# A change to a kernel

A Trainium2 kernel in raw Bass. Each change is traced through the code before it is run; then its result is given, and at the end why.

## The inputs

From the reference program:

~~~python
kernel_name = 'mk_decoder_postln_d1_seqx_r4_c6f8db'
~~~

The reference program's inputs, by name, type and shape:

~~~text
x: float32 [1, 2048, 256]
ctx_1024: float32 [1, 1601, 256]
L0_attn_Wq: float32 [256, 1024]
L0_attn_Wkv: float32 [256, 2048]
L0_attn_Wout: float32 [1024, 256]
L0_attn_b_out: float32 [256]
L0_attn_pos_emb: float32 [64, 64]
L0_xattn_Wq: float32 [256, 256]
L0_xattn_bq: float32 [256]
L0_xattn_Wk: float32 [256, 256]
L0_xattn_bk: float32 [256]
L0_xattn_Wv: float32 [256, 256]
L0_xattn_bv: float32 [256]
L0_xattn_Wo: float32 [256, 256]
L0_xattn_bo: float32 [256]
L0_ffn_U1: float32 [256, 64]
L0_ffn_V1: float32 [64, 1024]
L0_ffn_b1: float32 [1024]
L0_ffn_U2: float32 [1024, 64]
L0_ffn_V2: float32 [64, 256]
L0_ffn_b2: float32 [256]
~~~

## The kernel

This version passes the check below. Parts that the changes do not touch are left out, as marked.

~~~python
import concourse.bass as bass
from concourse import mybir
from contextlib import ExitStack
F32 = mybir.dt.float32
F32R = mybir.dt.float32r
I16 = mybir.dt.int16
I32 = mybir.dt.int32
ALU = mybir.AluOpType
ACT = mybir.ActivationFunctionType
AX = mybir.AxisListType
N, D = 2048, 256
H, C, T = 16, 64, 64
P = 128
NT = N // P
DC = D // P
BANK = 512
PAIRS = NT // 2
G = H * PAIRS
STEP = N // PAIRS
W = 176
BITS = 7
VW = C + 1
# ... lines 23 to 29 stand in the diff
LATE_SLOTS = 10
WINDOW0, WINDOW1 = 3, 6
FIRST = 4
LASTP = G - PAIRS
LASTV = G - NT
M = 1601
MT = (M + P - 1) // P
MR = M - (MT - 1) * P
MB = [(b * BANK, min(BANK, M - b * BANK)) for b in range((M + BANK - 1) // BANK)]
EARLY = 5
def wait_apart(eng, sem, value, waited):
    eng.wait_ge(sem, value)
    eng.sem_inc(waited, 1)
def slots_before(g, late):
    if late:
        return SLOTS0 + SLOTS * LASTP + LATE_SLOTS * (g - LASTP)
    return SLOTS0 + SLOTS * g
class Slots:
    def __init__(self, first=False, proj=True):
        self.turn0 = 0
        self.last = [1, 2, 3, 4]
        at = 6 if first else 5
        self.qk, self.values = at, at + 1
        at += 2 if proj else 0
# ... lines 54 to 62 stand in the diff
    def take(c, n):
        at[0] += c * n
        return flat[:, at[0] - c * n:at[0]].rearrange("p (c n) -> p c n", n=n)
# ... lines 66 to 75 left out
def attention(nc, A):
    x, Wq, Wkv, pos = A["x"], A["L0_attn_Wq"], A["L0_attn_Wkv"], A["L0_attn_pos_emb"]
    ident, attn, satmin, started, waited = A["ident"], A["attn"], A["satmin"], A["ident_ready"], A["waited"]
    with ExitStack() as ctx:
        def sb(name, shape, dt=F32):
            return ctx.enter_context(nc.sbuf_tensor(name, shape, dt))
        def pb(name, shape, dt=F32):
            return ctx.enter_context(nc.psum_tensor(name, shape, dt))
        def sem(name):
# ... lines 85 to 102 stand in the diff
        tanh = sb("tanh", [P, 2, W])
        twoP = sb("twoP", [P, 2, W])
        cut = sb("cut", [P, 2, W])
        rnd = sb("rnd", [P, 2, W])
        flo = rnd
        frac = cut
        dist = sb("dist", [P, 2, W], I16)
        mask = sb("mask", [P, BITS, 2, W], I16)
        z = sb("z", [P, 2, 2, W])
        prod = sb("prod", [P, 2, W])
        corr = prod
        ones = sb("ones", [P, W])
        twos = sb("twos", [P, W])
        ramp = sb("ramp", [P, 2, W])
        posx = cut[:, 0, 0:T]
# ... lines 118 to 121 left out
        Sc = pb("Sc", [P, 4 * BANK])
        near = pb("near", [P, BANK])
        ring = [pb(f"ring{i}", [P, BANK]) for i in range(2)]
        out = pb("out", [P, BANK])
        xs = probs[:, :, :].rearrange("p a (t d) -> p (a t) d", d=D)
        near_win = near[:, 0:2 * (W + T)].rearrange("p (i w) -> p i w", w=W + T)[:, :, 0:W]
        near_E = near[:, 0:2 * (W + T)].rearrange("p (i w) -> p i w", w=W + T)[:, :, W:W + T]
        x_in = [sem(f"x_in{j}") for j in range(NT // 4)]
# ... lines 130 to 135 stand in the diff
        dve_consts = sem("dve_consts")
        ramped = sem("ramped")
        tabled = sem("tabled")
        slot_full = sem("slot_full")
        slot_out = sem("slot_out")
        near_full = sem("near_full")
# ... lines 142 to 151 left out
        scanned = sem("scanned")
        shifted = sem("shifted")
        prod_done = sem("prod_done")
# ... lines 155 to 163 stand in the diff
                 + [f"mask {b}" for b in reversed(range(BITS))]
                 + [f"shift {b}" for b in reversed(range(1, BITS))]
                 + ["fractions", "slopes", "last shift"])
        CH = len(CHAIN)
        @block.sync
        def _(sp):
            for j in range(NT // 4):
                sp.dma_start(xs[:, 4 * j:4 * j + 4, :],
                             x[0, 4 * j * P:4 * (j + 1) * P, :].rearrange("(t p) d -> p t d", p=P))\
# ... lines 173 to 189 stand in the diff
                    sp.dma_start(wv[:, :, :],
                                 Wkv[:, bass.ds((h + 1) // 2 * 2 * C + H * C, 2 * C)]
                                 .rearrange("(c p) n -> p c n", p=P)).then_inc(w_in, 16)
            def load_tile(g):
                sp.dma_start(xv[:, :, :], xT[:, :, bass.ds((g % NT) * P, P)]).then_inc(xv_in, 16)
# ... lines 195 to 258 stand in the diff
            pool.wait_ge(consts, 1)
            nc.gpsimd.iota(rampi[:, :, :], [[0, 2], [-2, W]], base=2 * (W - 1),
                           channel_multiplier=0).then_inc(consts, 1)
            for half in range(2):
                pool.wait_ge(consts, 2 + half)
# ... lines 264 to 293 stand in the diff
                                     ring[1][:, 0:4 * C].rearrange("p (t e c) -> p t e c", c=C, e=2),
                                     ACT.Copy).then_inc(slot_out, 1)
            def values(g, base, k):
                act.wait_ge(slot_full, base + k + 1)
                nc.scalar.activation(V[:, bass.ds((g // NT + 1) % 2 * 2, 2), g % NT, 0:C],
                                     ring[k % 2][:, 0:2 * C].rearrange("p (e c) -> p e c", c=C),
                                     ACT.Copy).then_inc(slot_out, 1)
            def near_tanh(c):
                act.wait_ge(near_full, c + 1)
                nc.scalar.activation(tanh[:, :, :],
                                     near_win, ACT.Tanh, scale=0.5).then_inc(near_out, 1)
# ... lines 305 to 311 stand in the diff
                    near_table(0)
                if s == WINDOW1:
                    act.wait_ge(scanned, 2)
                    near_tanh(1)
            def transposed(u, base, slots):
                for s in range(4):
                    k = slots[s]
                    act.wait_ge(slot_full, base + k + 1)
                    nc.scalar.activation(probsT[:, u, 4 * s:4 * s + 4, :],
                                         ring[k % 2][:, :].rearrange("p (t q) -> p t q", q=P),
                                         ACT.Copy).then_inc(slot_out, 1)
            def scale(g, u, base, k):
# ... lines 324 to 326 left out
                nc.scalar.activation(attn[:, t * 2 + u, bass.ds(h * C, C)], ring[k % 2][:, 0:C], ACT.Copy,
                                     scale=rsum[:, u:u + 1]).then_inc(slot_out, 1)
            def empty_halves(g, u):
                act.wait_ge(out_full, g * 2 + u + 1)
                nc.scalar.activation(halves[:, u, :], out[:, 0:P], ACT.Copy).then_inc(halves_out, 1)
            def exps(g, u):
                act.wait_ge(bias_ready, g * 2 + u + 1)
                for half in range(2):
# ... lines 335 to 341 stand in the diff
                    empty_halves(g - 1, 0)
                    scale(g - 1, 0, base, at.turn0)
                    transposed(1, base, at.last)
                if near:
                    act.wait_ge(corr_done, g + 1)
                    near_table(g + 1)
                exps(g, 0)
# ... lines 349 to 355 stand in the diff
                    scale(g - 1, 1, base, at.turn1)
                transposed(0, base, at.now)
                if far:
# ... lines 359 to 377 stand in the diff
            transposed(1, base, at.last)
            empty_halves(G - 1, 1)
            scale(G - 1, 1, base, 5)
        @block.tensor
        def _(pe):
            pe.wait_ge(started, 2)
            for s in range(8):
# ... lines 385 to 387 left out
                for j in range(4):
                    last = nc.tensor.transpose(ring[s % 2][:, j * P:(j + 1) * P],
# ... lines 390 to 402 stand in the diff
            def project_values(s, base, k, ahead=False):
                if not ahead:
                    pe.wait_ge(xv_in, (s - PAIRS) * 16 + 16)
                pe.wait_ge(slot_out, base + k - 1)
                for i in range(2 if ahead else 1):
                    for c in range(DC):
                        tile = xT[:, c, (2 * s + i) * P:(2 * s + i + 1) * P] if ahead else xv[:, c, :]
                        last = nc.tensor.matmul(ring[k % 2][:, i * 2 * C:(i + 1) * 2 * C],
                                                tile, wv[:, c, :],
# ... lines 412 to 440 stand in the diff
                pe.wait_ge(slot_out, base + k - 1)
                for j in range(4):
                    last = nc.tensor.transpose(ring[k % 2][:, j * P:(j + 1) * P],
                                               probs[:, u, (4 * s + j) * P:(4 * s + j + 1) * P], ident[:, :])
                last.then_inc(slot_full, 1)
            def outputs(g, u, base, slots, empty=True, tiles=range(NT)):
# ... lines 447 to 449 left out
                    wait_apart(pe, v_in, g // PAIRS * 16 + 16, waited)
                for t in tiles:
# ... lines 452 to 458 stand in the diff
            def turn(g, u, base, k):
                pe.wait_ge(halves_out, g * 2 + u + 1)
# ... lines 461 to 472 stand in the diff
                if not first:
                    wait_apart(pe, exp_done, g * 4, waited)
                logits(par, 0, 1)
                if not first:
                    turn(g - 1, 0, base, at.turn0)
                    for s in range(4):
# ... lines 479 to 486 stand in the diff
                    outputs(g - 1, 1, base, at.last, tiles=range(FIRST, NT))
                wait_apart(pe, exp_done, g * 4 + 1, waited)
# ... lines 489 to 494 stand in the diff
                    transposes(0, base, at.now, s)
                if far:
                    pe.wait_ge(near_out, g * 2 + 4)
# ... lines 498 to 521 stand in the diff
            for s in range(4):
                transposes(1, base, at.last, s)
            outputs(G - 1, 1, base, at.last)
            turn(G - 1, 1, base, 5)
        @block.vector
        def _(dve):
# ... lines 528 to 531 left out
            dve.wait_ge(pos_in, 32)
            nc.vector.tensor_scalar(table[:, :], posx[:, ::-1], cut[:, 0, T - 1:T], float(C) ** 0.5,
# ... lines 534 to 540 stand in the diff
            nc.vector.memset(satmin[:, :], 1e30).then_inc(ramped, 1)
            def after_scan(c, step):
                wait_apart(dve, scanned, c * SC + (SCANS.index(step) + 1), waited)
            def after(c, step):
                wait_apart(dve, shifted, c * CH + (CHAIN.index(step) + 1), waited)
# ... lines 546 to 550 left out
            def round_positions(c):
                after_scan(c, "scan 1")
                nc.vector.tensor_scalar(rnd[:, :, :], twoP[:, :, :], 2.0 * T - 3.0, RND2,
# ... lines 554 to 556 left out
            def scan_floors(c):
                after_scan(c, "round")
                for i in range(2):
                    nc.vector.tensor_tensor_scan(flo[:, i, ::-1], twos[:, :], rnd[:, i, ::-1], RND2 - 2.0,
                                                 ALU.add, ALU.min).then_inc(shifted, 1)
            def distances(c):
                after(c, "floor 1")
                nc.vector.tensor_tensor(dist[:, :, :], ramp[:, :, :], flo[:, :, :],
                                        ALU.subtract).then_inc(shifted, 1)
            def masks(c):
                after(c, "distances")
                for b in reversed(range(BITS)):
                    nc.vector.tensor_scalar(mask[:, b, :, :], dist[:, :, :], 2 << b, None,
                                            ALU.bitwise_and).then_inc(shifted, 1)
            def shift(c, b):
                top = b == BITS - 1
                after(c, f"mask {b}" if top else f"shift {b + 1}")
                if top:
                    wait_apart(dve, near_out, c * 2 + 2, waited)
                k = W - (1 << b)
                nc.vector.copy_predicated(z[:, 0, :, 0:k], mask[:, b, :, 0:k],
                                          z[:, 0, :, 1 << b:W]).then_inc(shifted, 1)
            def clamp(c):
                nc.vector.tensor_scalar(cut[:, :, :], twoP[:, :, :], 2.0 * T - 3.0, 1.0,
                                        ALU.min, ALU.add).then_inc(shifted, 1)
            def fractions(c):
                nc.vector.scalar_tensor_tensor(frac[:, :, :], flo[:, :, :], RND2, cut[:, :, :],
                                               ALU.subtract, ALU.subtract).then_inc(shifted, 1)
            def slopes(c):
                after(c, "shift 1")
                nc.vector.tensor_tensor(z[:, 1, :, 1:W], z[:, 0, :, 0:W - 1], z[:, 0, :, 1:W],
                                        ALU.subtract).then_inc(shifted, 1)
            def last_shift(c):
                after(c, "slopes")
                for i in range(2):
                    last = nc.vector.copy_predicated(
                        z[:, :, i, 1:W - 1], mask[:, 0, i, 1:W - 1].unsqueeze(1).broadcast_to([P, 2, W - 2]),
                        z[:, :, i, 2:W])
                last.then_inc(shifted, 1)
            def corrections(c):
                dve.wait_ge(prod_done, c + 1)
                nc.vector.scalar_tensor_tensor(corr[:, :, 1:W], prod[:, :, 1:W], -0.5, z[:, 0, :, 1:W],
                                               ALU.mult, ALU.add).then_inc(corr_done, 1)
            def half_max(g, u, half):
                dve.wait_ge(bank_full, g * 4 + (u * 2 + half + 1))
# ... lines 602 to 624 left out
            def body(g, late=False, first=False, chain=True, scan=True):
                c = g + 1
                base = slots_before(g, late)
                half_max(g, 0, 0)
                if not first:
                    corrections(g)
                add_window(g, 0)
                if chain:
                    scan_floors(c)
                window_max(g, 0)
                bias(g, 0)
                if chain:
                    distances(c)
                if not first:
                    add_halves(g - 1, 1)
                if chain:
                    clamp(c)
                if not first:
                    invert(g - 1, 1, base)
                if chain:
                    masks(c)
                    shift(c, 6)
                    shift(c, 5)
                half_max(g, 1, 0)
                if chain:
                    shift(c, 4)
                add_window(g, 1)
                if chain:
                    shift(c, 3)
                window_max(g, 1)
                if chain:
                    shift(c, 2)
                bias(g, 1)
                if chain:
                    shift(c, 1)
                    fractions(c)
                    slopes(c)
                add_halves(g, 0)
                if scan:
                    scan_positions(c + 1)
                invert(g, 0, None if first else base + (Slots().turn0 + 1))
                if scan:
                    round_positions(c + 1)
                if chain:
                    last_shift(c)
# ... lines 670 to 693 left out
def general_attention(nc, A):
    x, Wq, Wkv, pos = A["x"], A["L0_attn_Wq"], A["L0_attn_Wkv"], A["L0_attn_pos_emb"]
    ident, attn, satmin, waited = A["ident"], A["attn"], A["satmin"], A["waited"]
    with ExitStack() as ctx:
        def sb(name, shape, dt=F32):
            return ctx.enter_context(nc.sbuf_tensor("all_" + name, shape, dt))
        def pb(name, shape, dt=F32):
            return ctx.enter_context(nc.psum_tensor("all_" + name, shape, dt))
        def sem(name):
            return ctx.enter_context(nc.semaphore("all_" + name))
# ... lines 704 to 714 left out
        q_now = sb("q_now", [C, P])
        posx = sb("posx", [C, T])
        table = sb("table", [C, T])
# ... lines 718 to 724 left out
        probsT = sb("probsT", [P, NT, P])
        nbias = sb("nbias", [P, 1])
        rsum = sb("rsum", [P, 1])
        Sc = pb("Sc", [P, 4 * BANK])
        tab = pb("tab", [P, BANK])
        ring = [pb(f"ring{i}", [P, BANK]) for i in range(2)]
# ... lines 731 to 737 left out
        w_in = sem("w_in")
        xv_in = sem("xv_in")
        consts = sem("consts")
        slot_full = sem("slot_full")
        slot_out = sem("slot_out")
# ... lines 743 to 759 left out
        block = ctx.enter_context(nc.Block())
# ... lines 761 to 764 left out
        def _(sp):
            with sp.If(needed(sp) > 0):
# ... lines 767 to 774 left out
                with sp.Fori(0, H) as h:
                    wait_apart(sp, slot_full, h * HEAD + X_SLOTS, waited)
                    for dst, src, lo in ((wq, Wq, 0), (wk, Wkv, 0), (wv, Wkv, H * C)):
                        sp.dma_start(dst[:, :, :], src[:, bass.ds(h * C + lo, C)]
                                     .rearrange("(c p) n -> p c n", p=P)).then_inc(w_in, 16)
                    for s in range(PAIRS):
                        wait_apart(sp, slot_full, h * HEAD + (X_SLOTS + 2 * (N // BANK) + s), waited)
                        sp.dma_start(xv[:, :, :], xT[:, :, s * 2 * P:(s + 1) * 2 * P]).then_inc(xv_in, 16)
        @block.scalar
        def _(act):
            with act.If(needed(act) > 0):
                def empty(n, par, dst, src, **kw):
                    act.wait_ge(slot_full, n + 1)
                    nc.scalar.activation(dst, src, ACT.Copy, **kw).then_inc(slot_out, 1)
                act.wait_ge(consts, 2)
                for s in range(X_SLOTS):
                    half, c = s // 4, s % 4 // 2
                    at = half * N // 2 + s % 2 * BANK
                    empty(s, s % 2, xT[:, c, at:at + BANK], ring[s % 2][:, :])
                with act.Fori(0, H) as h:
                    base = h * HEAD + X_SLOTS
                    for b in range(N // BANK):
                        empty(base + b, b % 2, qT[:, b * BANK:(b + 1) * BANK], ring[b % 2][0:C, :],
                              scale=C ** -0.5)
# ... lines 799 to 803 left out
                    with act.Fori(0, NT) as t:
                        u = h * NT + t
                        act.wait_ge(slot_out, h * HEAD + t * 4 + (X_SLOTS + PROJ))
                        nc.scalar.activation(q_now[:, :], qT[:, bass.ds(t * P, P)], ACT.Copy).then_inc(q_ready, 1)
                        act.wait_ge(logits_full, u + 1)
                        nc.scalar.activation(probs[:, :], Sc[:, :], ACT.Tanh, scale=0.5).then_inc(tanh_done, 1)
                        nc.scalar.activation(etab[:, :], tab[:, 0:T], ACT.Copy).then_inc(etab_done, 1)
# ... lines 811 to 817 left out
        def _(pe):
            pe.wait_ge(sat_done, 1)
            nc.tensor.transpose(out[0:1, 0:P], satrow[:, 0:1], ident[:, :]).then_inc(sat_turned, 1)
            with pe.If(needed(pe) > 0):
                for s in range(X_SLOTS):
                    half, c = s // 4, s % 4 // 2
                    pe.wait_ge(x_in, 16 * half + 16)
                    if s >= 2:
                        pe.wait_ge(slot_out, s - 1)
                    for j in range(4):
                        lo = (s % 2 * 4 + j) * D + c * P
# ... lines 829 to 831 left out
                pe.wait_ge(consts, 4)
                with pe.Fori(0, H) as h:
# ... lines 834 to 852 left out
                    with pe.Fori(0, NT) as t:
# ... lines 854 to 861 left out
                        for s in range(4):
                            wait_apart(pe, slot_out, h * HEAD + t * 4 + (X_SLOTS + PROJ + s - 1), waited)
                            for j in range(4):
                                lo = (4 * s + j) * P
# ... lines 866 to 929 left out
def cross_and_ffn(nc, A, out):
    with ExitStack() as ctx:
        def sb(name, shape, dt=F32):
            return ctx.enter_context(nc.sbuf_tensor(name, shape, dt))
        def pb(name, shape, dt=F32):
            return ctx.enter_context(nc.psum_tensor(name, shape, dt))
        def sem(name):
            return ctx.enter_context(nc.semaphore(name))
        ident, attn, started, waited = A["ident"], A["attn"], A["ident_ready"], A["waited"]
# ... lines 939 to 960 left out
        at = sb("at", [P, KI * P])
# ... lines 962 to 986 left out
        half = sb("half", [P, 1])
# ... lines 988 to 990 left out
        Sc = pb("Sc2", [P, 4 * BANK])
        ring = [pb(f"ring2{i}", [P, BANK]) for i in range(2)]
# ... lines 993 to 1001 left out
        slot_out = sem("slot_out2")
# ... lines 1003 to 1043 left out
        block = ctx.enter_context(nc.Block())
# ... lines 1045 to 1102 left out
            def body(t, X=True, Z=True):
                s = numbered(NORM, ("X" if X else "") + ("Z" if Z else ""))
                base = at_iteration(NORM, t, 0)
                if Z:
                    inverse_deviation(base + s["x2"], 1)
                    pool.wait_ge(x2_done, t)
                    nc.gpsimd.tensor_tensor(x2b[:, :], x2[:, :], b2[:, :], ALU.add).then_inc(x2b_done, 1)
                if X:
                    input_residual(t + 1)
                    inverse_deviation(base + s["x1"], 0)
                    pool.wait_ge(x1_done, t + 2)
                    nc.gpsimd.tensor_tensor(x1b[:, (t + 1) % 2, :], x1[:, :], bo[:, :], ALU.add)\
                        .then_inc(x1b_done, 1)
                if Z:
                    inverse_deviation(base + s["x3"], 2)
# ... lines 1118 to 1128 left out
        def _(act):
# ... lines 1130 to 1143 left out
            for lo, k in VSLOTS:
                rows = MR if lo + k == MT else P
# ... lines 1146 to 1148 left out
            def body(t, stages):
                s = numbered(ORDER, stages)
                base = at_iteration(ORDER, t, CTX_SLOTS) if stages != "Z" else end_of(ORDER, CTX_SLOTS)
                def out_of(name, dst, src, func=ACT.Copy, **kw):
                    empty(base + s[name], dst, src, func, par=s[name] % 2, **kw)
                def chunks(r):
                    return r[:, 0:DC * P].rearrange("p (c q) -> p c q", q=P)
                def quad(r):
                    return r[:, :].rearrange("p (c q) -> p c q", q=P)
                if "Z" in stages:
                    out_of("cnT", cnT[:, :, :], chunks)
                if "X" in stages:
                    for j in range(2):
                        out_of(f"atT{j}", atT[:, 4 * j:4 * j + 4, :], quad)
                if "Y" in stages:
                    act.wait_ge(bias_ready, t + 1)
                    nc.scalar.activation(pr[:, :], Sc[:, 0:M], ACT.Exp, bias=nbias[:, 0:1]).then_inc(exp_done, 1)
                if "Z" in stages:
                    out_of("x2T", x2T[:, :, :], chunks)
                if "Y" in stages:
                    for j in range(2):
                        out_of(f"prT{j}", prT[:, 4 * j:4 * j + 4, :], quad)
                if "Z" in stages:
                    out_of("pT", pT[0:R, :], lambda r: r[0:R, 0:P])
                if "Y" in stages:
                    out_of("prT2", prT[:, 8:12, :], quad)
                    out_of("prT3", prT[0:MR, 12, :], lambda r: r[0:MR, 0:P])
                if "Z" in stages:
                    for j in range(2):
                        out_of(f"h{j}", hT[:, 4 * j:4 * j + 4, :], quad, ACT.Gelu_apprx_tanh)
                if "X" in stages:
                    out_of("x1T", x1T[:, :, :], chunks)
                if "Z" in stages:
                    out_of("qT", qT[:, :], lambda r: r[0:R, 0:P])
                if "X" in stages:
                    act.wait_ge(slot_full, base + s["QT"] + 1)
                    for c in range(DC):
                        last = nc.scalar.activation(QT[:, c, :], ring[s["QT"] % 2][:, c * P:(c + 1) * P],
                                                    ACT.Identity, bias=bq[:, c:c + 1])
                    last.then_inc(slot_out, 1)
# ... lines 1189 to 1196 left out
        def _(pe):
# ... lines 1198 to 1201 left out
            for c in range(DC):
                for b, (lo, w) in enumerate(MB):
                    if n >= 2:
                        pe.wait_ge(slot_out, n - 1)
                    for j in range((w + P - 1) // P):
                        rows = min(P, w - j * P)
# ... lines 1208 to 1221 left out
            for lo, m in VSLOTS:
                pe.wait_ge(slot_out, n - 1)
                for j in range(m):
                    rows = MR if lo + j == MT - 1 else P
# ... lines 1226 to 1232 left out
            def body(t, stages):
# ... lines 1234 to 1251 left out
                def scores(b):
                    lo, w = MB[b]
# ... lines 1254 to 1257 left out
                def four_transposes(name, src, first, count=4, last_rows=P):
                    r = slot(name)
                    for j in range(count):
                        lo = (first + j) * P
# ... lines 1262 to 1313 left out
                def weighted(tiles):
                    for k in tiles:
                        rows = MR if k == MT - 1 else P
# ... lines 1317 to 1366 left out
        def _(dve):
# ... lines 1368 to 1378 left out
            def body(t, stages):
                X, Y, Z = (q in stages for q in "XYZ")
                s = numbered(NORM, stages)
                last_z = stages == "Z"
                base = end_of(NORM, 0) if last_z else at_iteration(NORM, t, 0)
                if Z:
                    dve.wait_ge(x1b_done, t)
                    norm(base + s["x2"], base + s["x2"], 1, y2, x1b[:, (t + 1) % 2, :], x2, x2_done)
                if Y:
                    dve.wait_ge(s_full, t * 4 + 1)
                    bank_max(0)
                if Z:
                    scaled(base + s["x2"], 1, y2, x2, x2_done)
                if Y:
                    for b in range(1, 4):
                        dve.wait_ge(s_full, t * 4 + (b + 1))
                        bank_max(b)
                    dve.wait_ge(maxed, t * 4 + 4)
                    nc.vector.tensor_reduce(nbias[:, 0:1], mx[:, :], AX.X, ALU.max, negate=True)\
                        .then_inc(bias_ready, 1)
                if X:
                    dve.wait_ge(xb_done, t + 2)
                    norm(base + s["x1"], base + s["x1"], 0, y1, xb[:, :], x1, x1_done)
                    if not (isinstance(t, int) and t < 0):
                        dve.wait_ge(x1b_done, t + 1)
                    scaled(base + s["x1"], 0, y1, x1, x1_done)
                if Y:
                    dve.wait_ge(acc_full, t + 1)
                    nc.vector.reciprocal(rs[:, :], acc[:, D:D + 1]).then_inc(rs_done, 1)
                    dve.wait_ge(rs_done, t + 1)
                    nc.vector.scalar_tensor_tensor(cn[:, :], acc[:, 0:D], rs[:, 0:1], bv[:, :],
                                                   ALU.mult, ALU.add).then_inc(cn_done, 1)
                if Z:
                    dve.wait_ge(x2b_done, t)
                    norm(base + s["x3"], base + s["x3"], 2, y3, x2b[:, :], res, res_done)
                    if not (isinstance(t, int) and t == 1):
                        dve.wait_ge(stored, (t - 1) * 16)
                    scaled(base + s["x3"], 2, y3, res, res_done)
            def bank_max(b):
                lo, w = MB[b]
# ... lines 1419 to 1427 left out
def layer(nc, A, out):
    ctx = ExitStack()
    with ctx:
        def sb(name, shape, dt=F32):
            return ctx.enter_context(nc.sbuf_tensor(name, shape, dt))
        A["attn"] = sb("attn", [P, NT, H * C])
        A["xT"] = sb("xT", [P, DC, N])
        A["ctx_in"] = ctx.enter_context(nc.semaphore("ctx_in"))
        A["ident"] = ident = sb("ident", [P, P])
        A["satmin"] = sb("satmin", [P, 2])
        A["waited"] = ctx.enter_context(nc.semaphore("waited"))
        A["ident_ready"] = ident_ready = ctx.enter_context(nc.semaphore("ident_ready"))
# ... lines 1440 to 1467 left out
~~~

## The check

Each version is built for the chip and then run in the instruction-level simulator with its race detector on. The run must end, and the outputs must be finite and agree with the reference within bounds. A version can fail by a data race, a semaphore race, a deadlock, NaN or inf, wrong values, a read of memory that it has not written, or a refusal by the build. The simulator fills memory that was never written with NaN and refuses most reads of bytes that still belong to an earlier tile.

## Change 1, to the kernel above

~~~diff
--- before.py
+++ after.py
@@ -23,7 +23,7 @@
 RND2 = 1.5 * 2.0 ** 24
 TAIL = N - W
 HALF = N // 2
-QK = HALF + T
+NTAB = N + T
 SATURATED = 2.0 * T - 3.0
 SLOTS0 = 8 + 2 * PAIRS - 6
 SLOTS = 12
@@ -54,9 +54,6 @@
         self.turn1 = at
         at += 0 if first else 1
         self.now = [at, at + 1, at + 2, at + 3]
-def token_tile(ct):
-    bank, i = ct // 4, ct % 4
-    return 2 * (bank // 2 * 4 + bank % 2 + i // 2 * 2) + i % 2
 def early_parts(A):
     flat = A["xT"][:, :, :].rearrange("p c n -> p (c n)")
     at = [0]
@@ -85,18 +82,22 @@
             return ctx.enter_context(nc.semaphore(name))
         xT = A["xT"]
         xv = sb("xv", [P, DC, P])
-        wqk = sb("wqk", [P, DC, 3 * C])
+        wqk = sb("wqk", [P, DC, 2 * C])
         wv = sb("wv", [P, DC, 2 * C])
-        qk = sb("qk", [P, 2, 2, QK])
-        qk_scale = sb("qk_scale", [P, 2])
+        kk = sb("kk", [P, 2, NTAB], F32R)
+        q2 = sb("q2", [P, 2, N], F32R)
+        full = sb("full", [P, STEP])
+        hi = sb("hi", [P, STEP], F32R)
+        lo = sb("lo", [P, STEP], F32R)
+        qk_scale = sb("qk_scale", [P, 1])
         V = sb("V", [P, 4, NT, C])
         V_now = sb("V_now", [P, NT, C])
         halves = sb("halves", [P, 2, P])
         fold = sb("fold", [P, C])
         sums = sb("sums", [P, 2, 2])
         rowsum = sb("rowsum", [P, 2])
-        q_far = sb("q_far", [P, 2 * P])
-        q_now = sb("q_now", [P, 2 * P])
+        q_far = sb("q_far", [P, 2, 2 * P], F32R)
+        q_now = sb("q_now", [P, 2, 2 * P], F32R)
         probs = sb("probs", [P, 2, N])
         probsT = sb("probsT", [P, 2, NT, P])
         table = sb("table", [P, T])
@@ -130,6 +131,9 @@
         pos_in = sem("pos_in")
         w_in = sem("w_in")
         xv_in = sem("xv_in")
+        moved = sem("moved")
+        hi_done = sem("hi_done")
+        lo_done = sem("lo_done")
         far_in = sem("far_in")
         now_in = sem("now_in")
         consts = sem("consts")
@@ -155,9 +159,6 @@
         corr_done = sem("corr_done")
         block = ctx.enter_context(nc.Block())
         UNIT = 3
-        def queries(h, odd, block):
-            half = slice(0, C) if odd else slice(C, P)
-            return qk[half, h % 2, int(odd), bass.ds(block // 2 * STEP, STEP)]
         SCANS = ["scan 0", "scan 1", "round"]
         SC = len(SCANS)
         CHAIN = (["floor 0", "floor 1", "distances", "cut"]
@@ -173,17 +174,27 @@
                     .then_inc(x_in[j], 16)
             for half in range(2):
                 sp.dma_start(cut[half * C:(half + 1) * C, 0, 0:T], pos[:, :]).then_inc(pos_in, 16)
-            def load_far(g, odd):
+            def load_queries(dst, g, landed):
                 h, t = g // PAIRS, g % PAIRS
-                sp.dma_start(q_far[C:P, :], queries(h, odd, t)).then_inc(far_in, 16)
-            def load_now(g, odd):
-                h, t = g // PAIRS, g % PAIRS
-                sp.dma_start(q_now[0:C, :], queries(h, odd, t)).then_inc(now_in, 16)
-                sp.dma_start(q_now[C:P, :], queries(h, odd, t)).then_inc(now_in, 16)
+                at = bass.ds(t * STEP, STEP)
+                for part in range(2):
+                    src = q2[part * C:(part + 1) * C, h % 2, at].bitcast(F32)
+                    for half in range(2):
+                        sp.dma_start(dst[half * C:(half + 1) * C, part, :].bitcast(F32), src).then_inc(landed, 16)
+            def load_far(g):
+                load_queries(q_far, g, far_in)
+            def load_now(g):
+                load_queries(q_now, g, now_in)
+            def move(s):
+                h, b = s // PAIRS, (s + 7) % PAIRS
+                at = bass.ds(b * STEP, STEP)
+                for part, src in enumerate((hi, lo)):
+                    rows = slice(part * C, (part + 1) * C)
+                    sp.dma_start(q2[rows, h % 2, at].bitcast(F32), src[0:C, :].bitcast(F32)).then_inc(moved, 16)
+                    sp.dma_start(kk[rows, h % 2, at].bitcast(F32), src[C:P, :].bitcast(F32)).then_inc(moved, 16)
             def weights(h, values=True):
-                for part in range(2):
-                    sp.dma_start(wqk[:, :, part * 2 * C:part * 2 * C + C],
-                                 Wq[:, bass.ds(h * C, C)].rearrange("(c p) n -> p c n", p=P)).then_inc(w_in, 16)
+                sp.dma_start(wqk[:, :, 0:C],
+                             Wq[:, bass.ds(h * C, C)].rearrange("(c p) n -> p c n", p=P)).then_inc(w_in, 16)
                 sp.dma_start(wqk[:, :, C:2 * C],
                              Wkv[:, bass.ds(h * C, C)].rearrange("(c p) n -> p c n", p=P)).then_inc(w_in, 16)
                 if values:
@@ -195,64 +206,62 @@
             weights(0)
             sp.wait_ge(slot_out, 8)
             load_tile(0)
-            sp.wait_ge(slot_out, 8 + 3)
-            load_far(0, False)
-            load_now(0, False)
-            sp.wait_ge(slot_out, 8 + 5)
-            sp.wait_ge(near_full, 1)
-            load_far(1, True)
+            for s in range(PAIRS):
+                sp.wait_ge(lo_done, s + 1)
+                move(s)
+                if s == 1:
+                    sp.wait_ge(moved, 2 * 64)
+                    load_far(0)
+                    load_now(0)
+                if s == 4:
+                    sp.wait_ge(moved, 5 * 64)
+                    sp.wait_ge(near_full, 1)
+                    load_far(1)
             sp.wait_ge(slot_full, 8 + 2 * PAIRS)
             weights(1)
             def load_values(g):
                 sp.dma_start(V_now[:, :, :], V[:, (g // PAIRS) % 4, :, :]).then_inc(v_in, 16)
             sp.wait_ge(slot_out, 8 + 2 * PAIRS)
             load_values(0)
-            def body(g, odd, late=False, first=False, tile=True, far=True, head=False):
+            def body(g, late=False, first=False, tile=True, far=True, head=False):
                 base = slots_before(g, late)
+                if far:
+                    wait_apart(sp, near_full, g + 2, waited)
+                    wait_apart(sp, moved, (G if late else g + 4) * 64, waited)
+                    load_far(g + 2)
                 if head:
                     wait_apart(sp, out_full, g * 2, waited)
                     load_values(g)
-                if far:
-                    wait_apart(sp, near_full, g + 2, waited)
-                    wait_apart(sp, slot_out, 8 + 2 * PAIRS if first else base - 4, waited)
-                    load_far(g + 2, odd)
                 if tile:
                     wait_apart(sp, slot_full, base + Slots(first).values + 1, waited)
                     load_tile(g + 1)
+                if not late:
+                    wait_apart(sp, lo_done, g + (PAIRS + 1), waited)
+                    move(g + PAIRS)
                 wait_apart(sp, bank_full, g * 4 + 4, waited)
-                load_now(g + 1, not odd)
-            body(0, False, first=True)
-            body(1, True)
-            with sp.Fori(2, PAIRS, 2) as g:
-                body(g, False)
-                body(g + 1, True)
+                load_now(g + 1)
+            body(0, first=True)
+            with sp.Fori(1, PAIRS) as g:
+                body(g)
             weights(2)
             with sp.Fori(1, LASTV // PAIRS - 1) as h:
-                body(h * PAIRS, False, head=True)
-                body(h * PAIRS + 1, True)
-                with sp.Fori(2, PAIRS, 2) as t:
-                    body(h * PAIRS + t, False)
-                    body(h * PAIRS + t + 1, True)
+                body(h * PAIRS, head=True)
+                with sp.Fori(1, PAIRS) as t:
+                    body(h * PAIRS + t)
                 weights(h + 2)
-            body(LASTV - PAIRS, False, head=True)
-            body(LASTV - PAIRS + 1, True)
-            with sp.Fori(LASTV - PAIRS + 2, LASTV, 2) as g:
-                body(g, False)
-                body(g + 1, True)
+            body(LASTV - PAIRS, head=True)
+            with sp.Fori(LASTV - PAIRS + 1, LASTV) as g:
+                body(g)
             weights(H - 1, values=False)
-            body(LASTV, False, tile=False, head=True)
-            body(LASTV + 1, True, tile=False)
-            with sp.Fori(LASTV + 2, LASTP, 2) as g:
-                body(g, False, tile=False)
-                body(g + 1, True, tile=False)
+            body(LASTV, tile=False, head=True)
+            with sp.Fori(LASTV + 1, LASTP) as g:
+                body(g, tile=False)
             sp.wait_ge(slot_full, slots_before(LASTP - 1, False) + Slots().values + 1)
             load_early(sp, A, A["ctx_in"])
-            body(LASTP, False, late=True, tile=False, head=True)
-            body(LASTP + 1, True, late=True, tile=False)
-            with sp.Fori(LASTP + 2, G - 2, 2) as g:
-                body(g, False, late=True, tile=False)
-                body(g + 1, True, late=True, tile=False)
-            body(G - 2, False, late=True, tile=False, far=False)
+            body(LASTP, late=True, tile=False, head=True)
+            with sp.Fori(LASTP + 1, G - 2) as g:
+                body(g, late=True, tile=False)
+            body(G - 2, late=True, tile=False, far=False)
         @block.gpsimd
         def _(pool):
             nc.gpsimd.memset(fold[:, :], 0.0).then_inc(consts, 1)
@@ -264,30 +273,45 @@
                 nc.gpsimd.affine_select(out=fold[:, :], in_=fold[:, :], compare_op=ALU.not_equal, fill=1.0,
                                         base=-half * C, pattern=[[-1, C]], channel_multiplier=1).then_inc(consts, 1)
             pool.wait_ge(consts, 4)
-            for odd in range(2):
-                of_q, of_k = (slice(0, C), slice(C, P)) if odd else (slice(C, P), slice(0, C))
-                nc.gpsimd.memset(qk_scale[of_q, odd:odd + 1], C ** -0.5).then_inc(consts, 1)
-                nc.gpsimd.memset(qk_scale[of_k, odd:odd + 1], 1.0).then_inc(consts, 1)
-            def body(c):
+            nc.gpsimd.memset(qk_scale[0:C, :], C ** -0.5).then_inc(consts, 1)
+            nc.gpsimd.memset(qk_scale[C:P, :], 1.0).then_inc(consts, 1)
+            def remainder(s, beside=None):
+                pool.wait_ge(hi_done, s + 1)
+                if beside is not None:
+                    pool.wait_ge(moved, s * 64)
+                    wait_apart(pool, shifted, beside * CH + (CHAIN.index("shift 5") + 1), waited)
+                elif s:
+                    pool.wait_ge(moved, s * 64)
+                nc.gpsimd.tensor_tensor(lo[:, :], full[:, :], hi[:, :].bitcast(F32),
+                                        ALU.subtract).then_inc(lo_done, 1)
+            def slope_product(c):
                 pool.wait_ge(shifted, c * CH + CH)
                 nc.gpsimd.tensor_tensor(prod[:, :, 1:W], frac[:, :, 1:W], z[:, 1, :, 1:W],
                                         ALU.mult).then_inc(prod_done, 1)
-            with pool.Fori(0, G) as c:
-                body(c)
+            for s in range(PAIRS):
+                remainder(s)
+            slope_product(0)
+            with pool.Fori(0, LASTP) as g:
+                remainder(g + PAIRS, g + 1)
+                slope_product(g + 1)
+            with pool.Fori(LASTP, G - 1) as g:
+                slope_product(g + 1)
         @block.scalar
         def _(act):
             for s in range(8):
                 act.wait_ge(slot_full, s + 1)
                 nc.scalar.activation(xT[:, s % 2, s // 2 * BANK:(s // 2 + 1) * BANK], ring[s % 2][:, :],
                                      ACT.Copy).then_inc(slot_out, 1)
-            act.wait_ge(consts, 8)
+            act.wait_ge(consts, 6)
             act.wait_ge(dve_consts, 3)
-            def project(s, odd, base, k, alone=False):
-                h, b = s // PAIRS, (s + 7) % PAIRS
+            def project(s, base, k, alone=False):
                 act.wait_ge(slot_full, base + k + 1)
-                nc.scalar.activation(qk[:, h % 2, int(odd), bass.ds(b // 2 * STEP, STEP)], ring[k % 2][:, 0:STEP],
-                                     ACT.Copy, scale=qk_scale[:, int(odd):int(odd) + 1])\
+                if not (isinstance(s, int) and s == 0):
+                    act.wait_ge(lo_done, s)
+                    wait_apart(act, moved, s * 64, waited)
+                nc.scalar.activation(full[:, :], ring[k % 2][:, 0:STEP], ACT.Copy, scale=qk_scale[:, :])\
                     .then_inc(slot_out, 2 if alone else 1)
+                nc.scalar.activation(hi[:, :], ring[k % 2][:, 0:STEP], ACT.Copy, scale=qk_scale[:, :]).then_inc(hi_done, 1)
             def first_values(s, base):
                 act.wait_ge(slot_full, base + 2)
                 nc.scalar.activation(V[:, 0:2, bass.ds(s * 2, 2), 0:C].rearrange("p e t c -> p t e c"),
@@ -305,7 +329,7 @@
             def near_table(c):
                 nc.scalar.activation(z[:, 0, :, W - T:W], near_E, ACT.Copy).then_inc(near_out, 1)
             for s in range(PAIRS):
-                project(s, s % 2 == 0, 8 + s * 2, 0)
+                project(s, 8 + s * 2, 0)
                 first_values(s, 8 + s * 2)
                 if s == WINDOW0:
                     near_tanh(0)
@@ -335,7 +359,7 @@
                     cols = slice(half * 2 * BANK, (half + 1) * 2 * BANK)
                     nc.scalar.activation(probs[:, u, cols], Sc[:, cols], ACT.Exp, bias=nbias[:, u:u + 1],
                                          accum_out=sums[:, u, half:half + 1]).then_inc(exp_done, 1)
-            def body(g, odd, late=False, first=False, proj=True, val=True, far=True, near=True):
+            def body(g, late=False, first=False, proj=True, val=True, far=True, near=True):
                 base = slots_before(g, late)
                 at = Slots(first, proj)
                 if not first:
@@ -349,7 +373,7 @@
                 if not first:
                     empty_halves(g - 1, 1)
                 if proj:
-                    project(g + PAIRS, not odd, base, at.qk, alone=not val)
+                    project(g + PAIRS, base, at.qk, alone=not val)
                 if val:
                     values(g, base, at.values)
                 if not first:
@@ -359,19 +383,15 @@
                     act.wait_ge(scanned, g * SC + (SC + 2))
                     near_tanh(g + 2)
                 exps(g, 1)
-            body(0, False, first=True)
-            body(1, True)
-            with act.Fori(2, LASTV, 2) as g:
-                body(g, False)
-                body(g + 1, True)
-            with act.Fori(LASTV, LASTP, 2) as g:
-                body(g, False, val=False)
-                body(g + 1, True, val=False)
-            with act.Fori(LASTP, G - 2, 2) as g:
-                body(g, False, late=True, proj=False, val=False)
-                body(g + 1, True, late=True, proj=False, val=False)
-            body(G - 2, False, late=True, proj=False, val=False, far=False)
-            body(G - 1, True, late=True, proj=False, val=False, far=False, near=False)
+            body(0, first=True)
+            with act.Fori(1, LASTV) as g:
+                body(g)
+            with act.Fori(LASTV, LASTP) as g:
+                body(g, val=False)
+            with act.Fori(LASTP, G - 2) as g:
+                body(g, late=True, proj=False, val=False)
+            body(G - 2, late=True, proj=False, val=False, far=False)
+            body(G - 1, late=True, proj=False, val=False, far=False, near=False)
             base, at = slots_before(G, True), Slots(proj=False)
             empty_halves(G - 1, 0)
             scale(G - 1, 0, base, at.turn0)
@@ -390,13 +410,14 @@
                                                xs[:, s // 2 * 4 + j, s % 2 * P:(s % 2 + 1) * P],
                                                ident[:, :])
                 last.then_inc(slot_full, 1)
-            def project(s, odd, base, k, weights_at, alone=False):
+            def project(s, base, k, weights_at, alone=False):
                 b = (s + 7) % PAIRS
                 pe.wait_ge(w_in, weights_at)
+                if isinstance(s, int) and 0 < s < PAIRS:
+                    pe.wait_ge(hi_done, s)
                 pe.wait_ge(slot_out, base + k - 1)
-                at = 0 if odd else C
                 for c in range(DC):
-                    last = nc.tensor.matmul(ring[k % 2][:, 0:STEP], wqk[:, c, at:at + 2 * C],
+                    last = nc.tensor.matmul(ring[k % 2][:, 0:STEP], wqk[:, c, :],
                                             xT[:, c, bass.ds(b * STEP, STEP)],
                                             start=c == 0, stop=c == DC - 1)
                 last.then_inc(slot_full, 2 if alone else 1)
@@ -412,29 +433,30 @@
                                                 start=c == 0, stop=c == DC - 1)
                 last.then_inc(slot_full, 1)
             def window(c, par):
-                pe.wait_ge(far_in, c * 16 + 16)
+                pe.wait_ge(far_in, c * 64 + 64)
                 for i in range(2):
-                    last = nc.tensor.matmul(near[:, i * (W + T):(i + 1) * (W + T)], q_far[C:P, i * P:(i + 1) * P],
-                                            qk[C:P, par, 1, HALF - W:QK], start=True, stop=True)
+                    for part in range(2):
+                        last = nc.tensor.matmul(near[:, i * (W + T):(i + 1) * (W + T)],
+                                                q_far[:, part, i * P:(i + 1) * P], kk[:, par, TAIL:NTAB],
+                                                start=part == 0, stop=part == 1)
                 last.then_inc(near_full, 1)
             pe.wait_ge(consts, 4)
             pe.wait_ge(slot_out, 8)
             for s in range(PAIRS):
-                project(s, s % 2 == 0, 8 + s * 2, 0, 64)
+                project(s, 8 + s * 2, 0, 48)
                 project_values(s, 8 + s * 2, 1, ahead=True)
                 if s == WINDOW0:
-                    pe.wait_ge(tabled, 2)
+                    pe.wait_ge(tabled, 3)
                     window(0, 0)
                 if s == WINDOW1:
                     pe.wait_ge(near_out, 2)
                     window(1, 0)
             def logits(par, u, half):
-                cols = slice(half * BANK, (half + 1) * BANK)
-                for r in range(2):
-                    rows = slice(r * C, (r + 1) * C)
-                    bank = half * 2 + r
-                    last = nc.tensor.matmul(Sc[:, bank * BANK:(bank + 1) * BANK], q_now[rows, u * P:(u + 1) * P],
-                                            qk[rows, par, r, cols], start=True, stop=True)
+                for bank in (half * 2, half * 2 + 1):
+                    cols = slice(bank * BANK, (bank + 1) * BANK)
+                    for part in range(2):
+                        last = nc.tensor.matmul(Sc[:, cols], q_now[:, part, u * P:(u + 1) * P], kk[:, par, cols],
+                                                start=part == 0, stop=part == 1)
                 last.then_inc(bank_full, 1)
             def transposes(u, base, slots, s):
                 k = slots[s]
@@ -452,7 +474,7 @@
                     if t % 4 == 0:
                         pe.wait_ge(slot_out, base + slots[t // 4] + 1)
                     half = t % 2 * C
-                    last = nc.tensor.matmul(out[half:half + C, 0:P], V_now[:, token_tile(t), :], probsT[:, u, t, :],
+                    last = nc.tensor.matmul(out[half:half + C, 0:P], V_now[:, t, :], probsT[:, u, t, :],
                                             start=t < 2, stop=t >= NT - 2)
                 if tiles[-1] == NT - 1:
                     last.then_inc(out_full, 1)
@@ -461,12 +483,11 @@
                 pe.wait_ge(slot_out, base + k - 1)
                 nc.tensor.matmul(ring[k % 2][:, 0:C], halves[:, u, :], fold[:, :],
                                  start=True, stop=True).then_inc(slot_full, 1)
-            def body(g, odd, par, late=False, first=False, proj=True, val=True, far=True, far_par=None):
+            def body(g, par, late=False, first=False, proj=True, val=True, far=True, far_par=None):
                 base = slots_before(g, late)
                 at = Slots(first, proj)
-                pe.wait_ge(now_in, g * 32 + 32)
-                if first:
-                    pe.wait_ge(slot_out, 8 + 2 * PAIRS)
+                pe.wait_ge(now_in, g * 64 + 64)
+                wait_apart(pe, moved, (g // PAIRS * PAIRS + PAIRS) * 64, waited)
                 if not first:
                     wait_apart(pe, exp_done, g * 4 - 1, waited)
                 logits(par, 0, 0)
@@ -479,8 +500,8 @@
                         transposes(1, base, at.last, s)
                     outputs(g - 1, 1, base, at.last, tiles=range(FIRST))
                 if proj:
-                    weights_at = (g // PAIRS) * 64 + 128 if val else H * 64 - 16
-                    project(g + PAIRS, not odd, base, at.qk, weights_at, alone=not val)
+                    weights_at = (g // PAIRS) * 48 + 96 if val else H * 48 - 16
+                    project(g + PAIRS, base, at.qk, weights_at, alone=not val)
                 if val:
                     project_values(g + PAIRS, base, at.values)
                 if not first:
@@ -489,6 +510,8 @@
                 logits(par, 1, 0)
                 wait_apart(pe, exp_done, g * 4 + 2, waited)
                 logits(par, 1, 1)
+                if proj:
+                    wait_apart(pe, hi_done, g + (PAIRS + 1), waited)
                 if not first:
                     turn(g - 1, 1, base, at.turn1)
                 for s in range(4):
@@ -498,24 +521,23 @@
                     window(g + 2, par if far_par is None else far_par)
                 outputs(g, 0, base, at.now, empty=not first)
             def head(at, par, start=0, **kw):
-                with pe.Fori(start, PAIRS - 2, 2) as t:
-                    body(at + t, False, par, **kw)
-                    body(at + t + 1, True, par, **kw)
+                with pe.Fori(start, PAIRS - 2) as t:
+                    body(at + t, par, **kw)
                 if "late" in kw:
                     return
-                body(at + PAIRS - 2, False, par, far_par=1 - par, **kw)
-                body(at + PAIRS - 1, True, par, far_par=1 - par, **kw)
-            body(0, False, 0, first=True)
-            body(1, True, 0)
-            head(0, 0, start=2)
+                body(at + PAIRS - 2, par, far_par=1 - par, **kw)
+                body(at + PAIRS - 1, par, far_par=1 - par, **kw)
+            pe.wait_ge(hi_done, PAIRS)
+            body(0, 0, first=True)
+            head(0, 0, start=1)
             with pe.Fori(1, H - 3, 2) as h:
                 head(h * PAIRS, 1)
                 head(h * PAIRS + PAIRS, 0)
             head(LASTV - PAIRS, 1)
             head(LASTV, 0, val=False)
             head(LASTP, 1, late=True, proj=False, val=False)
-            body(G - 2, False, 1, late=True, proj=False, val=False, far=False)
-            body(G - 1, True, 1, late=True, proj=False, val=False, far=False)
+            body(G - 2, 1, late=True, proj=False, val=False, far=False)
+            body(G - 1, 1, late=True, proj=False, val=False, far=False)
             base, at = slots_before(G, True), Slots(proj=False)
             pe.wait_ge(exp_done, 4 * G)
             turn(G - 1, 0, base, at.turn0)
@@ -534,7 +556,12 @@
                                     ALU.subtract, ALU.mult).then_inc(tabled, 1)
             dve.wait_ge(tabled, 1)
             for par in range(2):
-                last = nc.vector.tensor_copy(qk[C:P, par, 1, HALF:QK], table[C:P, :])
+                last = nc.vector.tensor_copy(kk[:, par, N:NTAB], table[:, :])
+            last.then_inc(tabled, 1)
+            dve.wait_ge(tabled, 2)
+            for par in range(2):
+                last = nc.vector.tensor_tensor(kk[C:P, par, N:NTAB], table[C:P, :], kk[C:P, par, N:NTAB].bitcast(F32),
+                                               ALU.subtract)
             last.then_inc(tabled, 1)
             dve.wait_ge(consts, 2)
             nc.vector.tensor_scalar(ramp[:, :, :], rampi[:, :, :], RND2, None, ALU.add).then_inc(ramped, 1)
~~~

### Trace

1. The diff, hunk by hunk.
- `QK` becomes `NTAB = N + T = 2112`; `token_tile` is removed.
- `qk` is split into `kk` [P,2,2112] and `q2` [P,2,2048], both F32R. `full`, `hi`, `lo` [P,256] are new. `wqk` narrows, and `q_far`, `q_now` gain a part dimension.
- Semaphores `moved`, `hi_done`, `lo_done` are new; `queries` is removed.
- SP: `load_queries` (4 DMAs), `move` (4 DMAs), three weight DMAs per head, and a rewritten prologue and loops.
- Pool: two scale memsets, `remainder`, `slope_product`.
- ACT: `project` writes `full` and `hi`; loops step by one.
- PE: K=128 two-part matmuls in `window` and `logits`, `hi_done` and `moved` waits, natural tile order in `outputs`.
- DVE: the table goes into `kk`, and its remainder into rows C:P (`tabled` 3).

2. Space. Growth is kk 16896 + q2 16384 + three times 1024 + 2048 for the query tiles, minus qk 17408, minus 512 for wqk, about 20 KB. The printed tensors together with `attn` (65536) and `xT` (16384) come to about 199,000 bytes per partition. About 208 KiB (212,992) is usable. The few hidden tensors would need about 14,000 bytes to overflow; those visible by use (`nbias`, `rsum`) are small. The margin exceeds 5 KiB.

3. Arithmetic. `wqk[:, :, 0:C]` is Q and C:2C is K, so the ring holds q in partitions 0:64 and k in 64:128. `qk_scale[0:C]` is the C**-0.5 half, which matches. `move` puts hi into rows 0:64 and lo into rows 64:128 of both `q2` and `kk`. `load_queries` copies one part of q into both halves of `dst`. Part 0 therefore gives q_hi·(k_hi+k_lo) and part 1 gives q_lo·(k_hi+k_lo), which is the full product. For the table, rows 0:64 hold the rounded table and rows 64:128 `table - rounded`, the same scheme. Both halves of `table` come from `pos`.

4. Shapes. `TAIL:NTAB` is 1872:2112, 240 columns; two such groups fill 480 of the 512 in `near`. Group i=1 clears bits with `start`, but group 0 has already finished both parts. Each logits bank has its own pair. Token order: `Sc[:, cols]` is now natural, so `V_now[:, t, :]` matches `probsT[:, u, t, :]`. The last 176 columns were tokens 1872 to 2047 before and still are.

5. Operand rules. Does any DMA cast? Every F32R side is `.bitcast(F32)`, so the HWDGE copies do not cast. The Pool subtraction has only SBUF operands. The DVE remainder has both inputs starting at partition 64, one quadrant, and its in-place operand uses identical addresses. `dve.wait_ge(tabled, 2)` orders it after the copies. Whether the builder wants another mark on DMA-written F32R matmul operands, the Trainium skill does not say.

6. Ring reuse. `slot_out` rises after the `full` activation, while the `hi` activation still reads the ring. Can PE overwrite the bank? In the prologue all projects use ring 0; project(s+1) waits `hi_done` s+1. Before body 0, `pe.wait_ge(hi_done, PAIRS)`. In a normal body qk=5 and values=6 use different banks; turn1=7 is the next ring-1 user, and `wait_apart(pe, hi_done, g + (PAIRS + 1))` stands before it. In the first body qk=6 and the next ring-0 use is slot 8, again after the wait. With `alone`, nothing lies between. No conflict remains.

7. `full`, `hi`, `lo` reuse. ACT project(s) waits `lo_done` s, so Pool has read full and hi of s-1, and `moved` s*64, so the DMAs have read hi. Pool remainder(s) waits `hi_done` s+1 and `moved` s*64 before writing lo. `hi_done` also covers `full`, because ScalarE is strict FIFO and the hi activation is later. SP waits `lo_done` s+1 before move(s).

8. Semaphore counts of in-flight DMAs. The skill's DMA page warns that two DMAs sharing a semaphore can fill each other's count. Move s is issued only after lo_done s+1, which follows moved ≥ s*64, so all earlier moves have fully landed. Thresholds are multiples of 64 and cover whole groups. `load_far(g+2)` follows window(g+1), which waited for all of the previous far load; `load_now(g+1)` follows all logits of g. Those counts are exact too.

9. Data present before load. Block b comes from s with b=(s+7)%8: s=0 gives 7, s=1 gives 0, s=2 gives 1. load_far(0) and load_now(0) follow moved 128. load_far(1) follows 320. At g, load_far(g+2) needs at most move g+3, count g+4, as waited; g=6 needs s=9, count 10, which equals g+4. The late value is 128*64, and 8+120 moves make 128. Window(0) needs block 7, move 0. Window(8) at g=6 needs move 8, covered through far_in.

10. Overwriting the parity buffer. move(g+8) at g=8h writes head h+1 over head h-1. SP has passed bank_full 32h, so logits(8h-1) are done, and near_full 8h+2 covers the windows. The q_now and q_far DMAs out of `q2` had landed before those matmuls. PE waits moved (8h+8)*64 before logits of head h: g=0 gives 512, g=64 gives 4608, g=127 gives 8192. All close.

11. Deadlock, prologue. PE s=3 reaches window(0), needing tabled 3 and far_in 64; SP issued it at s=1 after two moves, which need only projects 0 and 1. SP s=4 needs near_full 1, and PE gives it before project 4. Window(1) at s=6 needs far_in 128, issued at s=4. Pool's slope_product(0) follows remainder(7), which needs hi_done 8; ACT's s=6 asks only scanned 2, not prod_done. The DVE prologue is partly left out.

12. Deadlock, steady. remainder(g+8) needs ACT project in iteration g, move(g+7) from SP body g-1, and shift 5 of chain g+1, issued in DVE body g. Shift 6 needs near_table(g+1), which ACT issues before exps(g,0). prod_done g+2 is first needed in DVE body g+1. SP's load_far, load_values and load_tile precede its lo_done wait, so PE iteration g gets all it needs. No cycle shows.

13. Counts at the ends. Weights: 15*48+32=752 equals `H*48-16`; g=8 asks 144, three sets. ACT runs 0, 1..111, 112..119, 120..125, 126, 127. PE has 0, 1..5, 6, 7, then whole heads with alternating parity. Pool's slope products are 0, 1..120, 121..127, which is 128. `consts` ends at 6 as waited. load_early's slot_full wait still covers the last xT read.

14. Weighing. No fault was found. The riskiest new access is the `hi` activation reading the ring after `slot_out` has risen; the `hi_done` waits on PE close it. The remaining doubt is the builder's treatment of F32R operands and hidden space. The forecast is a pass.

Verdict before the run: it passes the check (chance of passing: 82 in 100).

### Result

The version passed the check.

## Why change 1 passed

A near version failed with a data race:

~~~text
RaceCondition: Single-core race (core 0)
READ(full) without proper synchronization with prior op WRITE(full) which is Activation instruction #10, but this READ is only synchronized with Activation instructions through #9.
Prior Instruction I-1086 : ACT Activation out=[dt.float32@full_set:[[256, 128], [1, 256]]] in=[dt.float32@ring0_set:[[512, 128], [1, 256]], 0, dt.float32@qk_scale_set:[[1, 128], [1, 1]], 0] func=ActivationFunctionType.Copy  update:S[slot_out]++1
[cut]
~~~

From that version to this one:

~~~diff
--- before.py
+++ after.py
@@ -310,7 +310,7 @@
                     act.wait_ge(lo_done, s)
                     wait_apart(act, moved, s * 64, waited)
-                nc.scalar.activation(hi[:, :], ring[k % 2][:, 0:STEP], ACT.Copy, scale=qk_scale[:, :]).then_inc(hi_done, 1)
                 nc.scalar.activation(full[:, :], ring[k % 2][:, 0:STEP], ACT.Copy, scale=qk_scale[:, :])\
                     .then_inc(slot_out, 2 if alone else 1)
+                nc.scalar.activation(hi[:, :], ring[k % 2][:, 0:STEP], ACT.Copy, scale=qk_scale[:, :]).then_inc(hi_done, 1)
             def first_values(s, base):
                 act.wait_ge(slot_full, base + 2)
@@ -414,4 +414,6 @@
                 b = (s + 7) % PAIRS
                 pe.wait_ge(w_in, weights_at)
+                if isinstance(s, int) and 0 < s < PAIRS:
+                    pe.wait_ge(hi_done, s)
                 pe.wait_ge(slot_out, base + k - 1)
                 for c in range(DC):
@@ -509,4 +511,6 @@
                 wait_apart(pe, exp_done, g * 4 + 2, waited)
                 logits(par, 1, 1)
+                if proj:
+                    wait_apart(pe, hi_done, g + (PAIRS + 1), waited)
                 if not first:
                     turn(g - 1, 1, base, at.turn1)
@@ -524,4 +528,5 @@
                 body(at + PAIRS - 2, par, far_par=1 - par, **kw)
                 body(at + PAIRS - 1, par, far_par=1 - par, **kw)
+            pe.wait_ge(hi_done, PAIRS)
             body(0, 0, first=True)
             head(0, 0, start=1)
~~~

The risk is in ACT `project`, where two activations share two signals. Pool `remainder` reads both `full` and `hi`, but the only one of ACT `project`'s signals it waits on is `hi_done`, by `pool.wait_ge(hi_done, s + 1)`.

In the near version `hi` was written first and carried `hi_done`. That signal said nothing about the later write of `full`. The message names this: the write of `full` is Activation instruction #10, while the read is synchronized only through #9. Eight `xT` copies come first, then `hi` as #9 and `full` as #10.

Here `full` comes first and `.then_inc(hi_done, 1)` sits on the second activation. ScalarE is strict FIFO and an engine-attached increment fires on completion (skill pages), so `hi_done` covers both.

The swap moves the risk to the ring. `slot_out` now rises while the `hi` activation may still read `ring[k % 2]`. PE closes this:
- `pe.wait_ge(hi_done, s)` stands before each later prologue project.
- `pe.wait_ge(hi_done, PAIRS)` stands before body 0.
- `wait_apart(pe, hi_done, g + (PAIRS + 1), waited)` stands before `turn(g - 1, 1, ...)` and the `now` transposes.

Between a body's project and that wait, at most slot 6 (slot 7 in the first body) is filled, and it lies in the other ring bank; with `val=False` none is filled. The swap without these PE waits was not run.

On a chip. No chip run of this version is shown, and a pass in the simulator leaves that open.

The trace in hindsight. The forecast was right. Step 7 closes the near version's race: it says `hi_done` also covers `full`, because the `hi` activation is later. Step 6 closes the ring reuse that this order opens, and its slots recount correctly: 5, 6, 7, and in the first body 6, 7, 8. The pass settles for this check the two doubts of step 14: the F32R operands filled by DMA and the space in the hidden tensors. Step 2 rested partly on left-out tensors, and step 11 leaves part of the DVE prologue unseen.

To carry over. When one consumer reads two buffers written by successive activations but waits on one semaphore, check that the increment is on the later write. If an earlier activation already frees their shared PSUM source, check that the next writer of that bank also waits for the later read.
